# A change to a kernel

A Trainium2 kernel in raw Bass. Each change is traced through the code before it is run; then its result is given, and at the end why.

## The inputs

From the reference program:

~~~python
kernel_name = 'mk_gnn_resnorm_d2_gnn_r8_460da1'
~~~

The reference program's inputs, by name, type and shape:

~~~text
x: float32 [12500, 64]
src: int32 [400000]
dst: int32 [400000]
edge_attr_3: float32 [400000, 3]
L0_gnn_g: float32 [64, 192]
L0_gnn_mu: float32 [3, 3]
L0_gnn_sigma: float32 [3, 3]
L0_gnn_root_w: float32 [64, 64]
L0_gnn_bias: float32 [64]
L1_gnn_W_self1: float32 [64, 64]
L1_gnn_W_neigh1: float32 [64, 64]
L1_gnn_b1: float32 [64]
L1_gnn_W_self2: float32 [64, 64]
L1_gnn_W_neigh2: float32 [64, 64]
L1_gnn_b2: float32 [64]
~~~

## The kernel

This version passes the check below. Parts that the changes do not touch are left out, as marked.

~~~python
from contextlib import ExitStack
import concourse.bass as bass
from concourse import mybir
F32 = mybir.dt.float32
I32 = mybir.dt.int32
F16 = mybir.dt.float16
BF16 = mybir.dt.bfloat16
ALU = mybir.AluOpType
ACT = mybir.ActivationFunctionType
AX_X = mybir.AxisListType.X
P = 128
D = 64
K = 3
# ... lines 14 to 16 left out
NT = 98
KB = 32
W = 4
JW = P // W
NU = JW // 2
RU = 4
U = 4
CB = KB // U
HB = NT // 2
HP = NT + 1
GW = NT * W
CW = HP * W
NW = NT * JW
AW = K * D + 1
TW = 3 * D
PK = 4096
DT = 2
T4 = 16
# ... lines 35 to 40 stand in the diff
TW_ = T_X + 2 * JW + 2
LW = JW // 2
BIG = float(1 << 23)
PIECES = 14
PARTS = ((0, 26), (26, 24), (50, 24), (74, 24))
def gnn_kernel(nc, x, src, dst, attr, g, mu, sigma, root_w, bias, w_self1, w_neigh1, b1,
# ... lines 47 to 49 left out
    NB = NT * KB
    GE = KB * P
# ... lines 52 to 62 left out
    with ExitStack() as ctx:
        def sb(name, shape, dt=F32):
            return ctx.enter_context(nc.sbuf_tensor(name, shape, dt))
        def sem(name):
            return ctx.enter_context(nc.semaphore(name))
        rA = sb("rA", [P, NT * AW])
# ... lines 69 to 88 stand in the diff
        sq_nat = rA[0:NT, A * GE:(A + 1) * GE]
        wst = rA[:, 0:K * NB].rearrange("p (k b) -> p k b", k=K)
        w_nat = rB[0:NT, 0:K * GE].rearrange("p (k e) -> p k e", k=K)
# ... lines 92 to 95 left out
        src_st = rE[:, 0:NB].bitcast(I32)
        src_nat = rE[0:NT, o_src:o_src + GE]
        hi_st = rE[:, o_src:o_src + NB].bitcast(I32)
        dst_nat = rE[0:NT, o_dst:o_dst + GE]
        hit_t = rE[0:NT, o_dst:o_dst + KB * NT].rearrange("p (k t) -> p k t", t=NT)
        hit_j = rE[0:NT, o_dst + KB * NT:o_dst + KB * NT + KB * JW].rearrange("p (k j) -> p k j", j=JW)
        sel = rE[0:NT, o_dst:o_dst + JW * JW].rearrange("p (e j) -> p e j", j=JW)
        sel2 = rE[0:NT, o_dst + JW * JW:o_dst + 2 * JW * JW].rearrange("p (e j) -> p e j", j=JW)
        o = o_dst + KB * (NT + JW)
        tabf, rank = rE[:, o:o + TW_], rE[:, o + TW_:o + TW_ + JW]
        o += TW_ + JW
        hist = rE[:, o:o + 2 * JW].rearrange("p (c j) -> p c j", c=2)
        tb = rE[:, o + 2 * JW:o + 8 * JW].rearrange("p (k j) -> p k j", j=JW)
        o += 8 * JW
# ... lines 110 to 116 stand in the diff
        ring = rA[:, 0:2 * NT * P // 2].bitcast(BF16).rearrange("p (s h n) -> p s h n", s=2, n=P)
        x_all = rE[:, 600:600 + NT * D].rearrange("p (t d) -> p t d", d=D)
        o = 600 + NT * D
        cat0 = rE[:, o:o + 2048].rearrange("p (s t c) -> p s t c", s=2, t=4)
# ... lines 121 to 127 stand in the diff
        catT = gcol[:, 256:256 + 2 * P].rearrange("p (s c) -> p s c", s=2)
        tot = gcol[:, 512:512 + 2 * D].rearrange("p (s d) -> p s d", s=2)
# ... lines 130 to 138 left out
        cols = sb("cols", [P, 2, 4, KB])
# ... lines 140 to 148 left out
        iota = sb("iota", [P, P])
# ... lines 150 to 154 left out
        tile128 = sb("tile128", [P, NT])
# ... lines 156 to 162 left out
        zero = sb("zero", [P, 2 * P], BF16)
        local = sb("local", [P, CB])
# ... lines 165 to 174 left out
        sca = sb("sca", [P, 2, KB])
        scb = sb("scb", [P, 2, KB])
# ... lines 177 to 179 left out
        wi = sb("wi", [P, 2, KB], I32)
        wf = sb("wf", [P, 2, KB])
        cf = sb("cf", [P, 2, U])
        ci = sb("ci", [P, 2, U], I32)
        both, behind2, merged_i, parts_i, parts = sca, bmx, winw, wi, wf
        win_p = bmn
        pw = [ctx.enter_context(nc.psum_tensor(f"pw{i}", [P, 2, 512], F32)) for i in range(4)]
        pb = [pw[i // 2][:, i % 2, :] for i in range(8)]
        pu = [pw[0], pw[1], pw[3]]
        sums = pb[4]
        s_load = {k: sem(f"s_load_{k}") for k in ("src", "dst", "attr")}
        s_pad = sem("s_pad")
        s_const = sem("s_const")
        s_pre = sem("s_pre")
        s_wt = sem("s_wt")
# ... lines 195 to 215 left out
        s_tick = [sem(f"s_tick{k}") for k in range(5)]
        a_idx = [sem(f"a_idx{s}") for s in range(2)]
# ... lines 218 to 226 stand in the diff
        a_list = sem("a_list")
        a_hand = sem("a_hand")
# ... lines 229 to 231 left out
        a_evac = sem("a_evac")
# ... lines 233 to 237 left out
        x_add = sem("x_add")
        f_dig = sem("f_dig")
        f_st = [sem(f"f_st{k}") for k in range(len(PARTS))]
        f_step = sem("f_step")
# ... lines 242 to 258 left out
        dn = [{k: sem(f"d{n}_{k}") for k in ("sum", "cat", "tr", "ca", "mm", "post", "sd", "out0", "out1", "T")}
# ... lines 260 to 267 left out
        def evacuate(eng, n, done):
# ... lines 269 to 272 left out
            (eng.copy if eng is nc.scalar else eng.tensor_copy)(o, i).then_inc(done, 1)
# ... lines 274 to 282 left out
        NORM = ((11, 0, 28), (18, 28, 56), (25, 56, 84), (27, 84, NT))
# ... lines 284 to 288 left out
        def _(sp):
# ... lines 290 to 353 left out
            for part, (base, n) in enumerate(PARTS):
                end = part == len(PARTS) - 1
# ... lines 356 to 373 left out
            for part, (base, n) in enumerate(PARTS):
                sp.reg_mov(sent[part], 1)
                with sp.Fori(0, tiles[n], 1) as c:
# ... lines 377 to 380 left out
                    sp.sem_inc(s_tick[4], 1)
# ... lines 382 to 390 left out
            for part in range(len(PARTS)):
                sp.wait_ge(f_st[part], sp.snap(sent[part], min_val=1, max_val=1 << 24))
                sp.sem_inc(s_tick[4], 1)
# ... lines 394 to 412 left out
        def _(pool):
            pool.iota(iota[:], [[1, P]], base=0, channel_multiplier=0, allow_small_or_imprecise_dtypes=True).then_inc(s_const, 1)
            pool.wait_ge(s_const, 1)
            pool.iota(pidx[:], [[1, 1]], base=0, channel_multiplier=1, allow_small_or_imprecise_dtypes=True).then_inc(s_const, 1)
            pool.wait_ge(s_const, 2)
            pool.iota(iperm[:], [[1, NT], [NT, W]], base=0, channel_multiplier=0, allow_small_or_imprecise_dtypes=True).then_inc(s_const, 1)
            pool.wait_ge(s_const, 3)
            pool.iota(tile128[:], [[P, NT]], base=0, channel_multiplier=0, allow_small_or_imprecise_dtypes=True).then_inc(s_const, 1)
            pool.wait_ge(s_const, 4)
            pool.iota(tile_g[:], [[-GW * JW, NT]], base=0, channel_multiplier=0, allow_small_or_imprecise_dtypes=True).then_inc(s_const, 1)
            pool.wait_ge(s_const, 5)
# ... lines 424 to 435 stand in the diff
                                out=gath[:, s, u * CB + b, :], out_offset=None, in_=x,
                                in_offset=bass.IndirectOffsetOnAxis(ap=idx[:, s, u * CB + b:u * CB + b + 1], axis=0),
                            ).then_inc(a_g[s][u], 16)
        @block.scalar
        def _(act):
# ... lines 441 to 454 left out
            for j in range(K * A):
# ... lines 456 to 459 left out
            act.wait_ge(s_sq, 2 * K * A)
            for k in range(K):
                act.activation(w_nat[:, k, :], w_nat[:, k, :], ACT.Exp).then_inc(s_nat[2 + k], 1)
            for n in range(2 * QUADS, FIELDS * QUADS):
# ... lines 464 to 477 stand in the diff
                for u in range(U):
                    ahead = u < U - 1 or not last
# ... lines 480 to 492 stand in the diff
                        act.copy(stage[:, s, :, j * 2 * W:(j + 1) * 2 * W].rearrange("p h (w n) -> p w h n", w=2),
                                 pu[j % 3][:, :, 0:CW].rearrange("p w (h n) -> p w h n", n=W)).then_inc(a_evac, 1)
                        if ahead:
                            rows(s2, u2, jj)
# ... lines 497 to 502 stand in the diff
                for s in range(2):
# ... lines 504 to 506 left out
            def deviation_of(b, lo, hi):
                act.wait_ge(e_st, b + 1)
                act.activation(stat[:, 2, lo:hi], stat[:, 1, lo:hi], ACT.Sqrt, bias=eps_t[:], scale=1.0 / D).then_inc(e_sd, 1)
            def rows_of(c):
                s, n = c % 2, min(4, NT - 4 * c)
                act.copy(cat0[:, s, 0:n, K * D:2 * P], x_all[:, 4 * c:4 * c + n, :]).then_inc(e_xc, 1)
# ... lines 513 to 516 left out
            for c in range(25):
# ... lines 518 to 521 left out
                for h in range(2):
                    ins = act.copy(catT0[:, s, h, 0:n, :], pb[2 * s + h][:, 0:n * P].rearrange("p (t q) -> p t q", q=P))
                ins.then_inc(e_ca, 1)
# ... lines 525 to 536 left out
            for n in range(2):
# ... lines 538 to 541 left out
                def transposed(t, s):
                    act.wait_ge(m["tr"], t + 3)
                    act.wait_ge(m["mm"], t + 1)
                    act.copy(catT[:, s, :], pb[2 + s][:, 0:P]).then_inc(m["ca"], 1)
# ... lines 546 to 565 left out
        def _(pe):
# ... lines 567 to 590 left out
            for c in range(2):
                pe.wait_ge(s_hit, c + 1)
                for k in range(KB):
                    t = pe.matmul(pb[6 + c][0:NT, 0:JW], hit_t[:, k, :], hit_j[:, k, :], start=(k == 0), stop=(k == KB - 1))
                t.then_inc(s_hist, 1)
            pe.wait_ge(s_pre_t, 1)
            pe.matmul(pb[5][0:NT, 0:2], tri[0:NT, :], top[0:NT, :], start=True, stop=True).then_inc(s_tile, 1)
            pe.wait_ge(s_same, 1)
            pe.matmul(pb[4][0:NT, 256:257], ones_t, same_p[:, 0:1], start=True, stop=True).then_inc(s_same, 1)
# ... lines 600 to 602 left out
            pe.wait_ge(s_evv, done_dve(FIELDS * QUADS - 1))
            pe.wait_ge(s_tabw, 1)
# ... lines 605 to 618 stand in the diff
            def part_of(word, c, size, top):
                v = pe.snap(word, min_val=0, max_val=(1 << 24) - 1)
                return pe.snap(v // size if c else v % size, min_val=1, max_val=top)
            def pairs(bank, many, slot, before):
                ins = pe.matmul(bank[:, 0:1], zero[:, 0:P], zero[:, 0:1], start=True, stop=False, skip_group_check=True)
                if before is not None:
                    ins.then_inc(before, 1)
                with pe.Fori(0, many, 1):
                    q = pe.snap(xr, min_val=1, max_val=1 << 24)
                    r = slot(q)
                    pe.wait_ge(x_rdy, q)
                    for b in range(2):
                        ins = pe.matmul(bank[:, 0:CW], lo1h[:, bass.ds(r, 1), :, b].rearrange("p o c -> p (o c)"),
                                        comp[:, bass.ds(r, 1), b, :].rearrange("p o c -> p (o c)"), start=False, stop=False,
                                        skip_group_check=True)
                    ins.then_inc(x_used, 1)
                    pe.reg_add(xr, xr, 1)
            def rest(many):
                pe.wait_ge(x_add, pe.snap(xk, min_val=1, max_val=1 << 24))
                pairs(pb[5], many, lambda q: q % RU + RU, None)
                pe.reg_add(xk, xk, 1)
            def chunk(t, s, u):
                if u == 0:
                    pe.wait_ge(a_col, 32 * t + 33)
# ... lines 643 to 662 stand in the diff
                elif n >= 3:
                    pe.wait_ge(a_evac, t * NU + n)
            def unit(t, n, pairs_w):
                evacuated(t, n)
                pe.wait_ge(a_pair, t * NU + (n + 1))
                for w in range(2):
                    if pairs_w == 0:
                        r = 2 * n % (2 * RU)
                        ins = pe.matmul(pu[n % 3][:, w, 0:CW], lo_flat[:, r, w, :], comp[:, r, w, :], start=True, stop=True)
                        if n % (NU // U) == 2 and w == 0:
                            ins.then_inc(a_chunk, 1)
                    for p in range(pairs_w):
                        r = ((2 * n + w) * pairs_w + p) % (2 * RU)
                        for b in range(2):
                            ins = pe.matmul(pu[n % 3][:, w, 0:CW], lo1h[:, r, :, b], comp[:, r, b, :],
                                            start=(p == b == 0), stop=(p == pairs_w - 1 and b == 1))
                            if n % (NU // U) == 2 and w == p == b == 0:
                                ins.then_inc(a_chunk, 1)
                ins.then_inc(a_used, 1)
            def next_of(t):
                return pe.snap((t + 1) % 2, min_val=0, max_val=1)
            def first_tile(t):
                s = pe.snap(t % 2, min_val=0, max_val=1)
                pe.wait_ge(a_col, 32 * t + 33)
                pe.sem_inc(s_tick[0], 1)
                for u in range(U):
                    if u % 2 == 0:
                        pe.load(many_w, tab[0:1, bass.ds(s * TW_ + (T_X + u // 2 * LW), LW)])
                    for n in range(u * NU // U, (u + 1) * NU // U):
                        evacuated(t, n)
                        pe.sem_inc(s_tick[0], 1)
# ... lines 694 to 698 left out
                        if n % (NU // U) == 1:
# ... lines 700 to 706 left out
                pe.sem_inc(a_list, 1)
            def tile_counts(t, pairs_w, late=True):
                s = pe.snap(t % 2, min_val=0, max_val=1) if not isinstance(t, int) else t % 2
                for u in range(U):
                    for n in range(u * NU // U, (u + 1) * NU // U):
                        unit(t, n, pairs_w)
                        if late and n == 2 // max(1, pairs_w) - 1:
                            listed(next_of(t) if not isinstance(t, int) else 1 - t % 2)
                        if n % (NU // U) == 1:
                            chunk(t, s, u)
                pe.reg_mov(xw, words[T_X - T_TILES])
                pe.reg_mov(xn, words[T_XT - T_TILES])
            with pe.Fori(0, DT, 1) as i:
                first_tile(i)
            tile_counts(DT, 2, late=False)
            with pe.Fori(0, T4 - DT - 1, 1) as i:
                tile_counts(i + (DT + 1), 2)
            with pe.Fori(0, TM - T4, 1) as i:
                tile_counts(i + T4, 1)
            with pe.Fori(0, NT - 1 - TM, 1) as i:
                tile_counts(i + TM, 0)
            tile_counts(NT - 1, 0)
            listed((NT - 1) % 2)
            pe.wait_ge(s_bound, 1)
            pe.matmul(pb[5][0:1, 0:P], bound[:, 0:1], ident[:], start=True, stop=True).then_inc(s_bound, 1)
            pe.wait_ge(s_cfg, 5)
            planes = pe.value_load(cfg[0:1, 2:3], min_val=1, max_val=3)
            wins = pe.value_load(cfg[0:1, 3:4], min_val=1, max_val=JW)
            tiles = {n: pe.value_load(cfg[0:1, f:f + 1], min_val=1, max_val=n) for n, f in FIX.items()}
            fixed = pe.alloc_register("fixed")
            pe.reg_mov(fixed, 16)
            for part, (base, n) in enumerate(PARTS):
                with pe.Fori(0, tiles[n], 1):
                    pe.wait_ge(f_tab, pe.snap(fixed, min_val=16, max_val=16 * NT + 16))
                    pe.sem_inc(s_tick[0], 1)
# ... lines 742 to 751 left out
            def turned(c):
# ... lines 753 to 757 left out
                for h in range(2):
                    for t in range(n):
                        ins = pe.transpose(pb[2 * s + h][:, t * P:(t + 1) * P], cat0[:, s, t, h * P:(h + 1) * P], ident[:])
                ins.then_inc(e_tr, 1)
            def weighted(c):
# ... lines 763 to 766 left out
                for t in range(n):
                    for h in range(2):
                        ins = pe.matmul(pb[6 + s][:, t * D:(t + 1) * D], catT0[:, s, h, t, :], w0[:, h, :],
                                        start=(h == 0), stop=(h == 1))
                ins.then_inc(e_mm, 1)
# ... lines 772 to 780 left out
            for n in range(2):
# ... lines 782 to 788 left out
                def dense(t, s):
                    pe.wait_ge(m["sum"], t + 1)
                    pe.matmul(pb[s][:, 0:1], zero[:, 0:P], zero[:, 0:1], start=True, stop=False, skip_group_check=True)
                    with pe.Fori(0, planes, 1):
                        v = pe.snap(ready[s], min_val=16, max_val=1 << 24)
                        for h in range(2):
                            pe.wait_ge(d_ld[s][h], v)
                            for k in range(HB):
                                hi = h * HB + k
                                ins = pe.matmul(pb[s][:, 0:TW], ring[:, s, hi, :], table[:, hi].rearrange("p c d -> p (c d)"),
# ... lines 799 to 821 left out
        def _(dve):
# ... lines 823 to 899 left out
            for c in range(2):
                ins = V.tensor_scalar(inner[0:NT, c, :], inner[0:NT, c, :], top[0:NT, c:c + 1], None, ALU.max)
# ... lines 902 to 932 left out
            for c in range(2):
                V.tensor_copy(sca[0:NT, c, :], pb[6 + c][0:NT, 0:JW])
                ins = V.tensor_copy(hist[0:NT, c, :], pb[6 + c][0:NT, 0:JW])
# ... lines 936 to 950 left out
            for c in range(2):
                ins = V.tensor_scalar(upto[:, c, :], upto[:, c, :], pb[5][0:NT, c:c + 1], None, ALU.add)
            link(ins)
            first, pairs, flag, at, code, rest = [tb[0:NT, k, :] for k in range(6)]
# ... lines 955 to 1008 left out
            V.tensor_copy(iota_h[:], iota[:])
            V.tensor_scalar(win_p[:], iota[:, 0:JW], float(GW * P), None, ALU.mult)
            V.memset(comp[:].rearrange("p r b c -> p (r b) c")[:, :, GW:CW], 1.0)
            V.memset(gr[:], -1.0e6)
            V.memset(lr[:], -1.0)
            V.memset(wgath[:, :, :, K * D:AW], 1.0).then_inc(a_ones, 1)
            V.memset(bound[:], 0.0)
            dve.wait_ge(s_outw, 16 * K)
            dve.wait_ge(s_eva, done_act(FIELDS * QUADS - 1))
# ... lines 1018 to 1040 stand in the diff
                                locol[:, bass.ds(b, 2)][:, None, :].broadcast_to([P, P, 2]), ALU.is_equal)
                for h in range(2):
                    out_c = comp[:, r, h, 0:GW] if one else comp[:, bass.ds(r, 1), h, 0:GW].rearrange("p o c -> p (o c)")
                    if isinstance(base, float):
                        ins = V.tensor_scalar(out_c, iperm[:], base, gcol[:, bass.ds(b + h, 1)], ALU.add, ALU.is_equal)
                    else:
                        ins = V.tensor_scalar(out_c, iperm[:], gcol[:, bass.ds(b + h, 1)], base, ALU.subtract, ALU.is_equal)
                return ins
            def ones_at(r, j, at, even):
                V.tensor_tensor(lo1h[:, r], iota_2[:], lr[:, None, bass.ds(even, 2)].broadcast_to([P, P, 2]), ALU.is_equal)
                for h in range(2):
                    ins = V.tensor_scalar(comp[:, r, h, 0:GW], iperm[:], float(GW * j), gr[:, bass.ds(at + h, 1)],
# ... lines 1053 to 1064 left out
            def rest_used():
                dve.wait_ge(x_used, dve.snap(xr, min_val=1, max_val=1 << 24) + (2 * RU - 1))
            words = [dve.alloc_register(f"word{k}") for k in range(T_X + 2)]
# ... lines 1068 to 1072 left out
            def words_of(t, s):
                dve.wait_ge(a_col, t * 32 + 33)
# ... lines 1075 to 1100 stand in the diff
            def at_hand(t, pairs_w):
                dve.wait_ge(a_pair, t * NU)
# ... lines 1103 to 1109 left out
            def merge(t):
                dve.wait_ge(a_col, t * 32 + 33)
                dve.sem_inc(s_tick[3], 1)
# ... lines 1113 to 1118 left out
                V.tensor_scalar(gr[:, 0:AT1], gcol[:, bass.ds(b0, AT1)], tile_base(t), float(P), ALU.add, ALU.mult).then_inc(a_mrg, 1)
# ... lines 1120 to 1122 left out
                for j in range(JW):
# ... lines 1124 to 1126 left out
                    ins = V.tensor_copy(both[:, :, j], gr[:, bass.ds(at, 2)])
                ins.then_inc(a_mrg, 1)
                step(3)
                V.tensor_tensor(both[:], both[:], win_p[:, None, :].broadcast_to([P, 2, JW]), ALU.subtract).then_inc(a_mrg, 1)
                step(4)
                V.tensor_scalar(behind2[:], both[:, 0, :], 0.0, BIG, ALU.is_lt, ALU.mult).then_inc(a_mrg, 1)
# ... lines 1133 to 1140 left out
            def merged_counts(t, last=False):
                s = slot_of(t)
                dve.wait_ge(a_pair, t * NU)
# ... lines 1144 to 1146 left out
                for u in range(U):
                    for n in range(u * NU // U, (u + 1) * NU // U):
                        dve.wait_ge(a_used, t * NU + (n + 1))
                        r = 2 * n % (2 * RU)
                        for w in range(2):
                            j = 2 * n + w
                            V.tensor_scalar(lo_flat[:, r, w, :], iota_h[:], parts[:, 1, j:j + 1], None, ALU.is_equal)
                            ins = V.tensor_scalar(comp[:, r, w, 0:GW], iperm[:], parts[:, 0, j:j + 1], None, ALU.is_equal)
                        ins.then_inc(a_pair, 1)
# ... lines 1156 to 1165 left out
            def base_of(t):
                V.tensor_scalar(wbase[:], win_g[:], tile_base(t), None, ALU.add).then_inc(a_base, 1)
                dve.wait_ge(a_base, t + 1)
                dve.sem_inc(s_tick[3], 1)
# ... lines 1170 to 1172 left out
            def first_tile(t):
# ... lines 1174 to 1186 left out
                dve.wait_ge(a_evac, t * NU + (NU + 2))
                dve.sem_inc(s_tick[3], 1)
                bound_of(t, s)
            def listed(t, s):
                with dve.Fori(0, dve.snap(xn, min_val=1, max_val=JW), 1) as e:
                    v = dve.snap(xw[0], min_val=JW, max_val=(1 << 24) - 1)
                    j = dve.snap(v % JW, min_val=0, max_val=JW - 1)
                    b0, many = dve.snap(xw[1], min_val=0, max_val=NB), dve.snap(v // JW, min_val=1, max_val=NB // 2)
                    dve.wait_ge(a_used, t * NU + (NU + RU))
                    dve.sem_inc(s_tick[3], 1)
                    rest_of(b0, many, wbase[:, bass.ds(j, 1)])
                    dve.load(xw, tab[0:1, bass.ds(s * TW_ + e * 2 + (T_X + 2), 2)])
                    rest_used()
                    dve.wait_ge(a_evac, t * NU + (NU + 2))
                    counts = stage[:, bass.ds(s, 1), :, bass.ds(j * W, W)].rearrange("p o h n -> p (o h) n")
                    V.tensor_tensor(counts, pb[5][:, 0:CW].rearrange("p (h n) -> p h n", n=W), counts, ALU.add).then_inc(x_add, 1)
                    dve.reg_add(xk, xk, 1)
                dve.wait_ge(x_add, dve.snap(xk, min_val=1, max_val=1 << 24))
                bound_of(t, s)
            def tile_counts(t, pairs_w, late=True):
                s = slot_of(t)
                words_of(t, s)
                at_hand(t, pairs_w)
                if not late:
                    base_of(t)
                for u in range(U):
                    for n in range(u * NU // U, (u + 1) * NU // U):
                        dve.wait_ge(a_used, t * NU + (n + 1 + RU - RU // pairs_w))
                        for w in range(2):
# ... lines 1216 to 1221 left out
                            for p in range(pairs_w):
                                ins = ones_at((j * pairs_w + p) % (2 * RU), j, at + 2 * p, even + 2 * p)
                        ins.then_inc(a_pair, 1)
# ... lines 1225 to 1234 left out
            dve.wait_ge(x_used, dve.snap(xr, min_val=1, max_val=1 << 24) + (2 * RU - 1))
            dve.sem_inc(a_pair, DT * NU)
# ... lines 1237 to 1239 left out
            dve.wait_ge(a_used, T4 * NU + RU)
            for _ in range(22):
                dve.sem_inc(s_tick[3], 1)
            with dve.Fori(0, TM - T4, 1) as i:
                tile_counts(i + T4, 1)
            dve.wait_ge(a_pair, TM * NU)
            merge(TM)
            for _ in range(1):
                dve.sem_inc(s_tick[3], 1)
            with dve.Fori(0, NT - 1 - TM, 1) as i:
# ... lines 1250 to 1256 stand in the diff
            V.tensor_copy(bound[:, 0:1], stat[:, 0, 0:1]).then_inc(s_bound, 1)
            dve.wait_ge(s_bound, 2)
            link(V.tensor_reduce(stat[0:1, 0, 0:1], pb[5][0:1, 0:P], AX_X, ALU.max))
            link(V.tensor_scalar(stat[0:1, 0, 0:1], stat[0:1, 0, 0:1], 256.0, None, ALU.is_ge))
            for f, n in [(f, n) for n, f in FIX.items()] + [(2, 3), (3, JW), (4, PIECES)]:
                V.tensor_scalar(cfg[0:1, f:f + 1], stat[0:1, 0, 0:1], float(n - 1), 1.0, ALU.mult, ALU.add).then_inc(s_cfg, 1)
# ... lines 1263 to 1274 left out
            for part, (base, n) in enumerate(PARTS):
                dve.sem_inc(f_st[part], 1)
                dve.reg_mov(sent, 1)
                with dve.Fori(0, tiles[n], 1) as c:
# ... lines 1279 to 1281 left out
                    dve.sem_inc(s_tick[3], 1)
                    dve.wait_ge(f_tab, dve.snap(fixed, min_val=16, max_val=16 * NT + 16))
                    dve.sem_inc(s_tick[3], 1)
                    with dve.Fori(0, wins, 1) as cw:
# ... lines 1286 to 1290 left out
                        V.tensor_tensor(fbase[:], tile_g[:, bass.ds(v, 1)], win_g[:, bass.ds(w, 1)], ALU.add).then_inc(f_step, 1)
                        dve.wait_ge(f_step, q)
                        dve.sem_inc(s_tick[3], 1)
                        rest_of(dve.snap(word % PK, min_val=0, max_val=NB - 2), dve.snap(word // PK, min_val=1, max_val=NB // 2), fbase[:])
                        rest_used()
                        V.tensor_copy(f0, pb[5][:, 0:GW]).then_inc(f_step, 1)
                        dve.wait_ge(f_step, q + 1)
                        V.tensor_tensor(r1, pb[5][:, 0:GW], f0, ALU.subtract).then_inc(f_step, 1)
                        dve.wait_ge(f_step, q + 2)
                        digits = [stage[:, k, 0:NT, bass.ds(w * W, W)] for k in range(2)]
                        left = r1.rearrange("p (h n) -> p h n", n=W)
                        V.tensor_copy(digits[0], left).then_inc(f_step, 1)
                        dve.wait_ge(f_step, q + 3)
                        V.tensor_tensor(digits[1], left, digits[0], ALU.subtract).then_inc(x_add, 1)
                        dve.reg_add(xk, xk, 1)
                        dve.reg_add(step, step, 4)
                        dve.wait_ge(x_add, dve.snap(xk, min_val=1, max_val=1 << 24))
                        dve.sem_inc(s_tick[3], 1)
                    dve.sem_inc(f_dig, 1)
                    dve.reg_add(fixed, fixed, 16)
# ... lines 1311 to 1313 left out
                dve.sem_inc(s_tick[3], 1)
# ... lines 1315 to 1320 left out
            def scale(c, s, n):
                if c >= 2:
                    dve.wait_ge(e_tr, c - 1)
                V.tensor_tensor(cat0[:, s, 0:n, 0:K * D], acc[:, 4 * c:4 * c + n, 0:K * D],
                                rcnt[:, 4 * c:4 * c + n, None].broadcast_to([P, n, K * D]), ALU.mult).then_inc(e_cat, 1)
            def biased(c, s, n):
                dve.wait_ge(e_mm, c + 1)
                V.tensor_tensor(z0[:, s, 0:n, :], pb[6 + s][:, 0:n * D].rearrange("p (t d) -> p t d", d=D),
                                bias_t[:, 0:1, :].broadcast_to([P, n, D]), ALU.add).then_inc(e_z, 1)
            def residual(c, s, n):
                dve.wait_ge(e_y, c + 1)
                V.tensor_tensor(acc[:, 4 * c:4 * c + n, 0:D], y0[:, s, 0:n, :], x_all[:, 4 * c:4 * c + n, :], ALU.add).then_inc(e_res, 1)
            def normed_part(b, part):
                _, lo, hi = NORM[b]
# ... lines 1335 to 1338 left out
                if part == 0:
                    dve.wait_ge(e_res, (hi + 3) // 4)
                    dve.wait_ge(e_cat, (hi + 3) // 4)
# ... lines 1342 to 1345 left out
                elif part == 2:
                    link(V.tensor_tensor(h1, h0, h0, ALU.mult))
                    V.tensor_reduce(stat[:, 1, lo:hi], h1, AX_X, ALU.add).then_inc(e_st, 1)
# ... lines 1349 to 1378 left out
            for n in range(2):
                m = dn[n]
                table = (T1, T2)[n]
                dve.sem_inc(m["sum"], 2)
# ... lines 1383 to 1387 left out
                    V.tensor_reduce(tot[:, s, :], pb[s][:, 0:TW].rearrange("p (c d) -> p d c", c=3), AX_X, ALU.add).then_inc(m["sum"], 1)
# ... lines 1389 to 1398 left out
                def hidden(t, s, i):
                    dve.wait_ge(m["mm"], t + 3)
                    V.tensor_tensor(zt, pb[4 + s][:, 0:D], bias_t[:, 1, :], ALU.add).then_inc(d_st, 1)
# ... lines 1402 to 1405 left out
                    V.scalar_tensor_tensor(rt, zt, 0.0, piece_of(T2, t, 0), ALU.max, ALU.subtract).then_inc(d_st, 1)
# ... lines 1407 to 1409 left out
                    V.tensor_tensor(piece_of(T2, t, 2), rt, piece_of(T2, t, 1), ALU.subtract).then_inc(m["post"], 1)
                def normed(t, s, i):
# ... lines 1412 to 1421 left out
                    dve.sem_inc(s_tick[3], 1)
# ... lines 1423 to 1427 left out
                    V.tensor_scalar(ot[:, s, :], ht, bag[:, 0:1], rs, ALU.subtract, ALU.mult).then_inc(m["post"], 1)
# ... lines 1429 to 1441 left out
        "L1_gnn_W_self1", "L1_gnn_W_neigh1", "L1_gnn_b1", "L1_gnn_W_self2", "L1_gnn_W_neigh2", "L1_gnn_b2"]
def kernel(**inputs):
# ... lines 1444 to 1450 stand in the diff
        arrays[f"in_{name}"] = a
        args.append(nc.dram_tensor(f"in_{name}", a.shape, mybir.dt.from_np(a.dtype), kind="ExternalInput").ap())
# ... lines 1453 to 1457 left out
~~~

## The check

Each version is built for the chip and then run in the instruction-level simulator with its race detector on. The run must end, and the outputs must be finite and agree with the reference within bounds. A version can fail by a data race, a semaphore race, a deadlock, NaN or inf, wrong values, a read of memory that it has not written, or a refusal by the build. The simulator fills memory that was never written with NaN and refuses most reads of bytes that still belong to an earlier tile. The race detector takes semaphore waits and drains, with what follows from them, as order. Queue order serves between TensorE's matmuls and transposes, except in the row-tile case below; on another engine it does not order a compute instruction's write after an earlier compute instruction's read, whatever the distance. It also counts as data races, when nothing orders them, two engines on one PSUM bank and 32-partition quadrant, reads included; two matmuls from different row tiles of one tiling mode into one bank and quadrant; and two Pool instructions in which different Q7 cores both read or both write the same 16 partitions, the cores being counted from each operand's start partition. A wait on an engine's compute instruction covers its earlier compute instructions. Most reads of SBUF or PSUM bytes last written under another tensor's name are refused, padding included.

## Change 1, to the kernel above

~~~diff
--- before.py
+++ after.py
@@ -35,6 +35,10 @@
 TM = 48
 AT1, AT2 = 40, 104
 LP = AT2 + 8
+SB = 256
+RE = 13896
+ROWS = (1, 2, 1, 0)
+RB = sum(ROWS)
 T_WIN, T_B0, T_CHUNK, T_TILES, T_XT = 0, 11, 12, 12 + U, 12 + U + U // 2
 PO = 256
 T_X = T_XT + 1
@@ -69,20 +73,20 @@
         rB = sb("rB", [P, 2 * HP * P // 2])
         gcol = sb("gcol", [P, NB + 2])
         locol = sb("locol", [P, NB + 2], BF16)
-        rE = sb("rE", [P, 12872])
+        rE = sb("rE", [P, RE])
         acc = rA[:].rearrange("p (t a) -> p t a", a=AW)
         stage = rB[:].bitcast(BF16).rearrange("p (s h n) -> p s h n", s=2, n=P)
         gath = rE[:, 0:2 * KB * D].rearrange("p (s b d) -> p s b d", s=2, d=D)
         o = 2 * KB * D
         wgath = rE[:, o:o + 2 * CB * AW].rearrange("p (s b a) -> p s b a", s=2, a=AW)
         o += 2 * CB * AW
-        onehot = rE[:, o:o + CB * P].rearrange("p (b n) -> p b n", n=P)
-        o += CB * P
+        onehot = rE[:, o:o + 2 * CB * P].rearrange("p (s b n) -> p s b n", s=2, n=P)
+        o += 2 * CB * P
         comp = rE[:, o:o + RU * 4 * CW // 2].bitcast(F16).rearrange("p (r b c) -> p r b c", r=2 * RU, b=2)
         o_lo = o + RU * 4 * CW // 2
         lo1h = rE[:, o_lo:o_lo + RU * 4 * P // 2].bitcast(F16).rearrange("p (r c b) -> p r c b", r=2 * RU, b=2)
         lo_flat = rE[:, o_lo:o_lo + RU * 4 * P // 2].bitcast(F16).rearrange("p (r w c) -> p r w c", r=2 * RU, w=2)
-        assert o_lo + RU * 4 * P // 2 <= 12872
+        assert o_lo + RU * 4 * P // 2 <= RE
         o_src = 2 * KB * D
         o_dst = o
         attr_nat = rA[0:NT, 0:A * GE].rearrange("p (e a) -> p e a", a=A)
@@ -110,7 +114,7 @@
         wj = rE[:, o:o + 2 * KB].bitcast(I32).rearrange("p (c k) -> p c k", c=2)
         wg = rE[:, o + 2 * KB:o + 4 * KB].rearrange("p (c k) -> p c k", c=2)
         near, rel, place = [rE[:, o + k * JW:o + (k + 1) * JW] for k in range(3)]
-        assert o + 4 * KB <= 12872
+        assert o + 4 * KB <= RE
         dst_col = gcol[:, 0:NB]
         T1 = rB[:, 0:NT * TW // 2].bitcast(BF16).rearrange("p (t c d) -> p t c d", c=3, d=D)
         T2 = rE[:, 0:NT * TW // 2].bitcast(BF16).rearrange("p (t c d) -> p t c d", c=3, d=D)
@@ -121,7 +125,7 @@
         catT0 = rE[:, o + 2048:o + 4096].rearrange("p (s h t c) -> p s h t c", s=2, h=2, t=4)
         z0 = rE[:, o + 4096:o + 4608].rearrange("p (s t d) -> p s t d", s=2, d=D)
         y0 = rE[:, o + 4608:o + 5120].rearrange("p (s t d) -> p s t d", s=2, d=D)
-        assert o + 5120 <= 12872
+        assert o + 5120 <= RE
         f0 = rE[:, 0:GW // 2].bitcast(BF16)
         r1 = rE[:, 200:200 + GW]
         cat = gcol[:, 0:2 * P].rearrange("p (s c) -> p s c", s=2)
@@ -218,9 +222,11 @@
         a_col = sem("a_col")
         a_g = [[sem(f"a_g{s}{u}") for u in range(U)] for s in range(2)]
         a_wg = sem("a_wg")
+        a_wgd = sem("a_wgd")
+        a_land = sem("a_land")
         a_loc = sem("a_loc")
-        a_oh = sem("a_oh")
-        a_comb = sem("a_comb")
+        a_oh = [sem(f"a_oh{s}") for s in range(2)]
+        a_comb = [sem(f"a_comb{s}") for s in range(2)]
         a_add = sem("a_add")
         a_base = sem("a_base")
         a_chunk = sem("a_chunk")
@@ -424,12 +430,15 @@
             pool.iota(win_g[:], [[-GW, JW]], base=0, channel_multiplier=0, allow_small_or_imprecise_dtypes=True).then_inc(s_const, 1)
             pool.wait_ge(s_v, H_DONE)
             pool.wait_ge(s_src, 16)
-            pool.sem_inc(a_wg, 4 * 2 * U)
+            pool.sem_inc(a_wg, 2 * U)
+            pool.sem_inc(a_wgd, 2 * U)
             with pool.Fori(0, NT // 2, 1) as i:
                 for s in range(2):
                     pool.wait_ge(a_idx[s], 16 * (i + 1))
                     for u in range(U):
-                        pool.wait_ge(a_wg, 8 * U * i + (4 * U * s + 4 * u + 4))
+                        pool.wait_ge(a_wg, 2 * U * i + (U * s + u + 1))
+                        pool.sem_inc(s_tick[1], 1)
+                        pool.wait_ge(a_wgd, 2 * U * i + (U * s + u + 1))
                         pool.sem_inc(s_tick[1], 1)
                         for b in range(CB):
                             pool.indirect_dma_start(
@@ -464,14 +473,15 @@
                 if on_act(n):
                     evacuate(act, n, s_eva)
             act.sem_inc(a_evac, 2)
-            act.sem_inc(a_chunk, 1)
+            act.sem_inc(a_chunk, 2)
             def rows(s, u, v):
-                for b in range(2 * v, 2 * v + 2):
+                for b in range(sum(ROWS[:v]), sum(ROWS[:v + 1])):
                     bb = u * CB + b
                     for k in range(K):
                         ins = act.activation(wgath[:, u % 2, b, k * D:(k + 1) * D], gath[:, s, bb, :], ACT.Copy,
                                              scale=cols[:, s, 1 + k, bb:bb + 1])
-                ins.then_inc(a_wg, 1)
+                    if b == RB - 1:
+                        ins.then_inc(a_wg, 1)
             def windows(i, s, last):
                 act.wait_ge(a_st[s], 16 * i + 1)
                 act.sem_inc(s_tick[2], 1)
@@ -480,13 +490,13 @@
                     s2, u2 = (s, u + 1) if u < U - 1 else (1 - s, 0)
                     i2 = i if (u < U - 1 or s == 0) else i + 1
                     if ahead:
-                        act.wait_ge(a_chunk, 2 * U * i + (U * s + u + 1))
+                        act.wait_ge(a_chunk, 2 * U * i + (U * s + u + 2))
                         act.sem_inc(s_tick[2], 1)
                         if u2 == 0:
                             act.wait_ge(a_col, 64 * i2 + (32 * s2 + 33))
                             act.sem_inc(s_tick[2], 1)
                         act.wait_ge(a_g[s2][u2], 16 * CB * (i2 + 1))
-                        act.sem_inc(s_tick[2], 1)
+                        act.sem_inc(a_land, 1)
                     for jj in range(4):
                         j = 4 * u + jj
                         act.wait_ge(a_used, 2 * NU * i + (s * NU + j + RU + 1))
@@ -497,6 +507,7 @@
             act.wait_ge(a_ones, 1)
             act.wait_ge(a_col, 33)
             act.wait_ge(a_g[0][0], 16 * CB)
+            act.sem_inc(a_land, 1)
             for v in range(4):
                 rows(0, 0, v)
             with act.Fori(0, NT // 2 - 1, 1) as i:
@@ -605,14 +616,16 @@
             pe.sem_inc(a_used, RU)
             pe.sem_inc(x_used, 2 * RU)
             pe.sem_inc(x_add, 1)
-            pe.matmul(sums[:, 0:AW], zero[:, 0:P], zero[:, 0:AW], start=True, stop=True).then_inc(a_comb, 2)
-            oh = pe.alloc_register("oh")
+            for k in range(2):
+                pe.matmul(sums[:, k * SB:k * SB + AW], zero[:, 0:P], zero[:, 0:AW], start=True, stop=True).then_inc(a_comb[k], 1)
+            oh = [pe.alloc_register(f"oh{k}") for k in range(2)]
             xr = pe.alloc_register("xr")
             xk = pe.alloc_register("xk")
             many_w = [pe.alloc_register(f"many{k}") for k in range(LW)]
             xw = pe.alloc_register("xw")
             xn = pe.alloc_register("xn")
-            pe.reg_mov(oh, 1)
+            for k in range(2):
+                pe.reg_mov(oh[k], 1)
             pe.reg_mov(xr, 1)
             pe.reg_mov(xk, 1)
             words = [pe.alloc_register(f"word{k}") for k in range(T_X + 1 - T_TILES)]
@@ -643,20 +656,19 @@
                     pe.sem_inc(s_tick[0], 1)
                     pe.load(words, tab[0:1, bass.ds(s * TW_ + T_TILES, T_X + 1 - T_TILES)])
                 many = part_of(words[u // 2], u % 2, P, NT)
-                pe.wait_ge(a_wg, 4 * U * t + (8 * U + 4 * u + 4))
+                pe.wait_ge(a_wg, U * t + (2 * U + u + 1))
                 pe.sem_inc(s_tick[0], 1)
+                pe.wait_ge(a_wgd, U * t + (2 * U + u + 1))
+                pe.sem_inc(s_tick[0], 1)
+                side = u % 2
                 with pe.Fori(0, many, 1):
-                    k = pe.snap(oh, min_val=1, max_val=1 << 24)
-                    pe.wait_ge(a_add, k + 1)
-                    pe.sem_inc(s_tick[0], 1)
-                    for h in range(2):
-                        pe.wait_ge(a_oh, 2 * k + h)
-                        for b in range(CB // 2):
-                            bb = h * (CB // 2) + b
-                            ins = pe.matmul(sums[:, 0:AW], onehot[:, bb, :], wgath[:, u % 2, bb, :],
-                                            start=(bb == 0), stop=(bb == CB - 1))
-                        ins.then_inc(a_comb, 1)
-                    pe.reg_add(oh, oh, 1)
+                    k = pe.snap(oh[side], min_val=1, max_val=1 << 24)
+                    pe.wait_ge(a_oh[side], k + 1)
+                    for bb in range(CB):
+                        ins = pe.matmul(sums[:, side * SB:side * SB + AW], onehot[:, side, bb, :], wgath[:, side, bb, :],
+                                        start=(bb == 0), stop=(bb == CB - 1))
+                    ins.then_inc(a_comb[side], 1)
+                    pe.reg_add(oh[side], oh[side], 1)
             def evacuated(t, n):
                 if n == 0:
                     pe.wait_ge(a_evac, t * NU + 2)
@@ -1018,23 +1030,28 @@
             dve.wait_ge(s_evv, done_dve(FIELDS * QUADS - 1))
             link(V.memset(rA[:], 0.0))
             dve.sem_inc(a_add, 1)
-            dve.sem_inc(a_oh, 1)
+            for k in range(2):
+                dve.sem_inc(a_oh[k], 1)
             ck = dve.alloc_register("ck")
-            prev = dve.alloc_register("prev")
+            cs = [dve.alloc_register(f"cs{k}") for k in range(2)]
+            prev = [dve.alloc_register(f"prev{k}") for k in range(2)]
             xr = dve.alloc_register("xr")
             xk = dve.alloc_register("xk")
             many_w = [dve.alloc_register(f"many{k}") for k in range(LW)]
             xw = [dve.alloc_register(f"xw{k}") for k in range(2)]
             xn = dve.alloc_register("xn")
             dve.reg_mov(ck, 1)
-            dve.reg_mov(prev, 0)
+            for k in range(2):
+                dve.reg_mov(prev[k], 0)
+                dve.reg_mov(cs[k], 1)
             dve.reg_mov(xr, 1)
             dve.reg_mov(xk, 1)
-            def add_sums(k):
-                dve.wait_ge(a_comb, 2 * k)
+            def add_sums(k, side):
+                done = dve.snap(cs[side], min_val=1, max_val=1 << 24)
+                a = acc[:, bass.ds(dve.snap(prev[side], min_val=0, max_val=NT - 1), 1), :].rearrange("p t a -> p (t a)")
+                dve.wait_ge(a_comb[side], done)
                 dve.wait_ge(a_add, k)
-                a = acc[:, bass.ds(dve.snap(prev, min_val=0, max_val=NT - 1), 1), :].rearrange("p t a -> p (t a)")
-                V.tensor_tensor(a, sums[:, 0:AW], a, ALU.add).then_inc(a_add, 1)
+                V.tensor_tensor(a, sums[:, side * SB:side * SB + AW], a, ALU.add).then_inc(a_add, 1)
             def ones_of(r, b, base):
                 one = isinstance(r, int)
                 V.tensor_tensor(lo1h[:, r] if one else lo1h[:, bass.ds(r, 1)].rearrange("p o c b -> p (o c) b"), iota_2[:],
@@ -1075,26 +1092,34 @@
                 dve.sem_inc(s_tick[3], 1)
                 dve.load(words, tab[0:1, bass.ds(s * TW_, T_X + 2)])
             def prepare(t, s, u):
+                dve.wait_ge(a_land, U * t + (u + 1))
+                dve.sem_inc(s_tick[3], 1)
+                dve.wait_ge(a_chunk, U * t + (u + 1))
+                dve.sem_inc(s_tick[3], 1)
+                n, side = CB - RB, u % 2
+                here = cols[:, bass.ds(s, 1), :, u * CB:(u + 1) * CB].rearrange("p o f b -> p (o f) b")
+                V.tensor_tensor(wgath[:, side, RB:CB, 0:K * D].rearrange("p b (k d) -> p b k d", d=D),
+                                gath[:, bass.ds(s, 1), u * CB + RB:(u + 1) * CB, :].rearrange("p o b d -> p (o b) d")[:, :, None, :]
+                                .broadcast_to([P, n, K, D]),
+                                here[:, 1:1 + K, RB:CB].rearrange("p k b -> p b k")[:, :, :, None].broadcast_to([P, n, K, D]),
+                                ALU.mult).then_inc(a_wgd, 1)
                 first = part_of(words[T_CHUNK + u], 0, P, 0, NT - 1)
                 many = part_of(words[T_CHUNK + u], 1, P, 1, NT)
                 with dve.Fori(0, many, 1) as c:
                     k = dve.snap(ck, min_val=1, max_val=1 << 24)
                     tile = nc.s_assert_within(first + c, 0, NT - 1,
                                               skip_runtime_bounds_check_because="first + many <= NT")
-                    for h in range(2):
-                        lo, hi = h * (CB // 2), (h + 1) * (CB // 2)
-                        dve.wait_ge(a_comb, 2 * k + (h - 1))
-                        if h == 0:
-                            dve.wait_ge(a_oh, 2 * k - 1)
-                            V.tensor_scalar(local[:], cols[:, bass.ds(s, 1), 0, u * CB:(u + 1) * CB].rearrange("p o b -> p (o b)"),
-                                            tile128[:, bass.ds(tile, 1)], None, ALU.subtract).then_inc(a_loc, 1)
-                            dve.wait_ge(a_loc, k)
-                        else:
-                            add_sums(k)
-                            dve.reg_mov(prev, tile)
-                        V.tensor_tensor(onehot[:, lo:hi, :], iota[:, None, :].broadcast_to([P, CB // 2, P]),
-                                        local[:, lo:hi, None].broadcast_to([P, CB // 2, P]),
-                                        ALU.is_equal).then_inc(a_oh, 1)
+                    made = [dve.snap(cs[k], min_val=1, max_val=1 << 24) for k in range(2)]
+                    for k2 in range(2):
+                        dve.wait_ge(a_oh[k2], made[k2])
+                    V.tensor_scalar(local[:], here[:, 0, :], tile128[:, bass.ds(tile, 1)], None, ALU.subtract).then_inc(a_loc, 1)
+                    add_sums(k, side)
+                    dve.wait_ge(a_loc, k)
+                    V.tensor_tensor(onehot[:, side], iota[:, None, :].broadcast_to([P, CB, P]),
+                                    local[:, :, None].broadcast_to([P, CB, P]),
+                                    ALU.is_equal).then_inc(a_oh[side], 1)
+                    dve.reg_mov(prev[side], tile)
+                    dve.reg_add(cs[side], cs[side], 1)
                     dve.reg_add(ck, ck, 1)
             def tile_base(t):
                 return tile_g[:, t:t + 1] if isinstance(t, int) else tile_g[:, bass.ds(t, 1)]
@@ -1250,7 +1275,9 @@
                 merged_counts(i + TM)
             merged_counts(NT - 1, True)
             listed(NT - 1, (NT - 1) % 2)
-            add_sums(dve.snap(ck, min_val=1, max_val=1 << 24))
+            end = dve.snap(ck, min_val=1, max_val=1 << 24)
+            add_sums(end, 0)
+            add_sums(end + 1, 1)
             V.memset(x_all[:, NT - 1, :], 0.0).then_inc(e_clr, 1)
             dve.wait_ge(a_bnd, NT)
             link(V.tensor_reduce(stat[:, 0, 0:1], bound[:, 0:NT], AX_X, ALU.max))
@@ -1444,7 +1471,7 @@
     import numpy as np
     import concourse.bacc as bacc
     from concourse.bass_utils import run_bass_kernel_spmd
-    nc = bacc.Bacc("TRN2", target_bir_lowering=False, num_devices=1)
+    nc = bacc.Bacc("TRN2", target_bir_lowering=False, num_devices=1, dynamic_dma_scratch_size=8192)
     arrays, args = {}, []
     for name in _INS:
         a = np.ascontiguousarray(inputs[name])
~~~

### Trace

1. The hunks in order.
- Constants: SB=256, RE=13896, ROWS=(1,2,1,0), RB=4.
- `rE` grows from 12872 to RE. `onehot` gets two sides of 1024 floats, and later views of `rE` move up.
- The three asserts now use RE.
- Semaphores: `a_wgd` and `a_land` are new; `a_oh` and `a_comb` become one per side.
- Pool: `a_wg` now counts once per chunk, and `a_wgd` is waited on too.
- ACT: `rows` covers only b=0..3, `a_chunk` starts at 2, and `a_land` is incremented.
- PE: `sums` gets two column ranges in `pb[4]`, with per-side `oh` registers, and `chunk` has one wait per pass.
- DVE: `cs`, `prev` and `add_sums` are per side. `prepare` multiplies blocks 4..7 of `wgath`, then makes a full one-hot per pass.
- End: two final `add_sums`. The scratch size is set to 8192.

2. Space in `rE`: `gath` 4096, `wgath` to 4096+3088=7184, `onehot` to 9232, `comp` +3168=12400, `lo1h` +1024=13424, within 13896. With `o_dst`=9232 the preparation views run +4160=13392, +117=13509, +256=13765, +128=13893, also within 13896. `cat0` and its followers end at 6872+5120=11992. The growth is 1024 floats, 4 KiB per partition. The scratch is set to 8192 against the 16 KiB carveout the Trainium skill (SBUF) gives, which frees 8 KiB. The space closes.

3. Do moved views meet other data? `comp`, `lo1h` and `o_dst` all move by 1024, so their mutual overlaps are unchanged. The new side, 8208..9232, lies above `src_nat` (ends 8192) and below `o_dst`. All stay under the name `rE`. No printed view conflicts.

4. Rows. v=0 gives b=0, v=1 gives 1 and 2, v=2 gives 3, v=3 gives none. The increment is inside the loop at b=3, so an empty range cannot fail on a missing `ins`. Blocks 4..7 come from DVE: output, `gath` and `cols` all have shape [P,4,3,64]. That is three free dimensions, and the skill's DVE scalar page gives tensor_tensor three 3-D patterns. All operands are in SBUF, fp32, starting at partition 0. `cols` fields 1..3 match ACT's `cols[:, s, 1 + k, ...]`. The operation is legal and its values agree.

5. `a_wg` and `a_wgd`, with g=4t+u. Pool waits for g+1 with an initial 8, so g=7 passes at once and g=8 needs 9, meaning chunk 0 was consumed. A middle chunk g=100 needs 101, meaning chunk 92. PE waits `U * t + (2 * U + u + 1)` = g+9, so chunk g itself was made; the last, g=391, needs 400. Both producers increment once per chunk. This closes both reuse of `gath` and the reads of `wgath`.

6. `a_land`. ACT adds 1 after the first `a_g[0][0]` wait, then one after each later landing. DVE waits g+1: chunk 0 needs 1, chunk 1 needs 2, chunk 391 needs 392. ACT makes 1+391=392. The increment follows the blocking DMA wait on the ACT sequencer, so landing is ordered before DVE reads.

7. `a_chunk`. ACT writing rows g+1 waits g+2 with 2 initial, so chunks 0..g-1 are done. DVE writing chunk g waits g+1, so chunks through g-2 are done. The PE increment is on a matmul after the chunk, and covers it. `wgath[g%2]` was last read by chunk g-2, so reuse closes. This wait says nothing about chunk g-1.

8. `onehot` and one side of `sums`. `cs`=1 meets the initial `a_comb`=1; `cs`=2 needs PE's first pass on that side. Only after that are `onehot[:, side]` rewritten and the sum read. PE's pass k waits `a_oh[side]` >= k+1, and that one-hot follows the DVE `add_sums`. The same side closes in both directions. `local` is protected by the waits on both `a_oh` counts. `a_add` runs 1, 2, ..., end, end+1, so the additions to `acc` are in order.

9. Accumulation bits. `start=True` on one side clears the whole bank's bits. PE finishes one group before beginning the other, and the clear leaves data in place, so the waiting side's finished sum survives. No wrong value arises here.

10. Are the two sides in different banks? `sums = pb[4]` is one bank of 512 floats. Side 0 occupies 0..192 and side 1 occupies 256..448. It is one 2 KiB bank, and both touch all four quadrants. The Trainium skill (PSUM) says a TensorE write and a VectorE read on the same bank and quadrant collide even at disjoint columns. So DVE reading side s must be ordered against PE writing side 1-s.

11. Trace of that pair. DVE prepares chunk 1 and issues `a_oh[1]`; PE's chunk 1 passes may now run, writing columns 256..448. DVE prepares chunk 2 on side 0: `a_land` >= 3, `a_chunk` >= 3 (chunk 0 done), both `a_oh` counts (its own work), `a_comb[0]` >= the side 0 count (chunk 0's last pass), and `a_add` (its own). None of these waits for chunk 1's `a_comb[1]`. Then `V.tensor_tensor(a, sums[:, side * SB:...], a, ALU.add)` reads bank 4. The removed code had `dve.wait_ge(a_comb, 2 * k)`, which waited for PE's latest pass whatever the chunk.

12. Could `a_used` close it? For pairs_w=1, DVE at unit n waits t*NU+n+1 with 4 initial, so units through n-4 are done. PE runs chunk u between units 4u+1 and 4u+2. If chunk u+1 is prepared after unit 4u+5, only unit 4u+1 is known done, and chunk u may be running. Merged counts use the same bound. At pairs_w=2 units through n-2 are done, which would close it. A call after unit 4u+6 or later would close all three. The lines with the call are left out, so this depends on an unseen position. If such an order existed everywhere, the previous chunk would always be finished and a second side would gain little at chunk boundaries.

13. The start has the same shape. PE issues a zero matmul for each side, with separate increments. The first DVE `add_sums(1, 0)` waits only `a_comb[0]` >= 1, while the matmul on columns 256..448 signals `a_comb[1]`. `a_land` and `a_chunk` come from ACT and do not cover that matmul. The initial `x_used` increment precedes it. Only a ring wait past eight pairs in the first tile could cover it, and that depends on data and unseen lines.

14. The end: `listed(NT - 1, ...)` runs at least once and waits `a_used` for all units, which follow chunk 3 on PE. So the final reads of both sides are ordered.

15. Deadlock: DVE's prepare waits on chunk g-2 and on a landing that ACT reports after chunk g-2 too. PE's chunk g waits for that chunk's products and, at u == 0, for `a_col`. No cycle appears in the printed lines.

16. Weighing: space, shapes, counts and same-side reuse close. What stays open is one bank shared by PE on one side and DVE on the other, at each chunk switch and at the first read; no printed wait in `prepare` or `add_sums` orders them. The forecast is a PSUM bank race, with some doubt because the call's position is unseen.

Verdict before the run: it fails with a data race (chance of passing: 30 in 100).

### Result

The version failed with a data race.

~~~text
PsumBankConflict: PSUM bank conflict (core 0): DVE READ(pw2) and the earlier PE WRITE(pw2) both use PSUM bank 4, partitions 0-31, and nothing orders them: the earlier instruction is PE instruction #3262 and engine DVE is only synchronized with PE instructions through #3254.
Prior Instruction I-5556 :  PE Matmult out=[dt.float32@pw2_set:[[1024, 128], [1, 193]]] in=[dt.float32@rE_set+5447:[[13896, 128], [1, 193]], dt.float32@rE_set+8080:[[13896, 128], [1, 128]]] start_tensor_calc=False stop_tensor_calc=True tile_size=(128, 128) tile_position=(0, 0)  update:S[a_comb0]++1
Current Instruction I-17821 : DVE TensorTensor out=[dt.float32@rA_set:R[DVE_tmp_17826][[18914, 128], [1, 193]]] in=[dt.float32@pw2_set+256:[[1024, 128], [1, 193]], dt.float32@rA_set:R[DVE_tmp_17826][[18914, 128], [1, 193]]] op=AluOpType.add  update:S[a_add]++1
~~~

## Trying a fix

Step 11 found it: DVE I-17821 reads side 1 (pw2+256) in bank 4, covered only through PE #3254, while #3262 ends a side 0 pass signalling `a_comb0`. `add_sums` must also wait for the other side; no spare bank is free for a second sum.

~~~diff
--- before.py
+++ after.py
@@ -1050,4 +1050,6 @@
                 done = dve.snap(cs[side], min_val=1, max_val=1 << 24)
                 a = acc[:, bass.ds(dve.snap(prev[side], min_val=0, max_val=NT - 1), 1), :].rearrange("p t a -> p (t a)")
+                dve.wait_ge(a_comb[1 - side], dve.snap(cs[1 - side], min_val=1, max_val=1 << 24))
+                dve.sem_inc(s_tick[3], 1)
                 dve.wait_ge(a_comb[side], done)
                 dve.wait_ge(a_add, k)
~~~

`cs[1 - side]` equals the initial count plus every pass already handed to PE on that side, so both zero matmuls and all issued passes precede the read. Later passes wait for a one-hot issued after it, which closes the reverse order. The removed code also waited for the latest pass, so a deadlock is unlikely. What remains is a fault at left-out lines, such as reuse of `cols` or of the moved views, hidden until now. Chance of passing: 77 in 100.

The patched version passed the check.

The run confirms that waiting for both sides cures the fault in the simulator; the patched version was not run on a chip. It gives up overlap: `add_sums`, and the one-hot issued after it, now wait for the other side's latest pass. The zero matmul of step 13 was never tested alone. The wait could also stand in `prepare`, before its `add_sums`; by step 14 the two closing calls are ordered without it. That form was not run.

## Why change 1 failed

The deciding rule is from the Trainium skill (PSUM): disjoint columns of one bank and quadrant still collide. Each read must come after the matmuls already handed to PE, and later matmuls must come after the read. Before the change one `a_comb` covered every earlier pass, and `pe.wait_ge(a_add, k + 1)` held PE until the add was done. The change removed both.

On a chip an overlap raises an error and can spoil the read.

The trace in hindsight. The forecast was right. Step 11 decided it, and step 10 supplied the single bank.

Step 11 names the removed `a_comb` wait but omits the removed `pe.wait_ge(a_add, k + 1)`, which guarded the opposite order. After the change the wait for `a_oh[side]` guards that order only for passes whose one-hot is issued after the read. A pass on the other side whose one-hot was issued earlier could have no order with the read until the patch.

Step 12 recounts correctly, but where `prepare` is called among the units is left out; its remark that a second side "would gain little" is a guess. The message settles that doubt: at least one such read is unordered.

Step 13's pair, the first side 0 read against the side 1 zero matmul, is not the pair in the message, so only step 11 found the reported fault. It was not run separately, and it also rested on left-out lines. The patched version orders it, since the first read waits for both counts.

To carry over. When one PSUM accumulator is split into two with a semaphore each, check that the halves lie in different banks or quadrants, or that each read of one half is ordered, before or after, against every matmul into the other half.
